# A change to a kernel

A Trainium2 kernel in raw Bass. Each change is traced through the code before it is run; then its result is given, and at the end why.

## The inputs

From the reference program:

~~~python
kernel_name = 'mk_xattn_ffn_d1_seqx_r8_71bc03'
~~~

The reference program's inputs, by name, type and shape:

~~~text
x: float32 [16, 128, 128]
ctx_1024: float32 [16, 128, 128]
L0_xattn_Wq: float32 [8, 64]
L0_xattn_bq: float32 [64]
L0_xattn_Wk: float32 [8, 64]
L0_xattn_bk: float32 [64]
L0_xattn_Wv: float32 [8, 64]
L0_xattn_bv: float32 [64]
L0_xattn_Wo: float32 [1024, 128]
L0_xattn_bo: float32 [128]
L0_ffn_router_w: float32 [128, 8]
L0_ffn_wv: float32 [8, 128, 512]
L0_ffn_sv: float32 [8, 1, 512]
L0_ffn_w: float32 [8, 128, 512]
L0_ffn_s: float32 [8, 1, 512]
L0_ffn_w1: float32 [8, 512, 128]
L0_ffn_s1: float32 [8, 1, 128]
~~~

## The kernel

This version passes the check below. Parts that the changes do not touch are left out, as marked.

~~~python
from contextlib import ExitStack
import concourse.bass as bass
from concourse import mybir
ALU = mybir.AluOpType
ACT = mybir.ActivationFunctionType
AX_X = mybir.AxisListType.X
# ... lines 7 to 13 stand in the diff
NG = NT // G
H = 16
HD = 8
DK = 64
QW = (HD + 1) * H
E = 8
F = 512
FC = F // P
TOP = 2
ROWW = P + 2
TOKENS = NT * P
REGION = TOKENS + P
TILES = (TOP * TOKENS + E * (P - 1)) // P
SPARE = TOP * G
assert SPARE >= TILES - TOP * TOKENS // P
EARLY_G = NG // 2
EARLY = -(-(TOP * TOKENS * EARLY_G // NG - E * (P - 1)) // P)
LEFT = TILES - EARLY
ROWS = E * REGION + SPARE * P
NOWHERE = 1 << 20
XB = 12
EPS = 1e-5
SCALE = DK ** -0.5
def xattn_moe_kernel(nc, x, ctx, Wq, bq, Wk, bk, Wv, bv, Wo, bo, router_w, wv, sv, w, s, w1, s1, out):
    stack = ExitStack()
# ... lines 39 to 47 stand in the diff
        routed = nc.dram_tensor("routed", [ROWS, ROWW], F32, kind="Internal").ap()
        expert_out = nc.dram_tensor("expert_out", [TOP * TOKENS, P], F32, kind="Internal").ap()
        ident = sb("ident", [P, P])
        ones = sb("ones", [P, P])
        before = sb("before", [P, P])
        head_mask = sb("head_mask", [P, H])
        minus_half = sb("minus_half", [P, NT])
        eps = sb("eps", [P, NT])
# ... lines 56 to 58 left out
        tile_edges = sb("tile_edges", [P, E, NT])
# ... lines 60 to 78 left out
        x_sb = sb("x_sb", [P, NT, P])
        ctx_sb = sb("ctx_sb", [P, NT, P])
        ctx_ig = sb("ctx_ig", [P, NT, HD, H])
        stats = sb("stats", [P, NT, 6])
        mv = sb("mv", [P, NT, 2])
        rstd = sb("rstd", [P, NT])
        shift = sb("shift", [P, NT])
        vtmp = sb("vtmp", [P, NT])
        xn = sb("xn", [P, 2, P])
        xnT = sb("xnT", [P, 2, P])
        q_sb = sb("q_sb", [P, 2, HD + 1, H])
# ... lines 90 to 96 stand in the diff
        z0 = sb("z0", [P, 2, P + H])
        z = sb("z", [P, 2, P])
        zT = sb("zT", [P, 2, P])
# ... lines 100 to 105 left out
        dest = sb("dest", [P, NT, TOP])
# ... lines 107 to 123 left out
        over = sb("over", [P, E, NT])
# ... lines 125 to 131 left out
        w_off = sb("w_off", [P, TILES], I32)
        s_off = sb("s_off", [P, TILES], I32)
        row_off = sb("row_off", [P, TILES], I32)
        pad_off = sb("pad_off", [P, E], I32)
        early_end = sb("early_end", [P, 1 + E])
        early = sb("early", [P, E + 1])
# ... lines 138 to 162 stand in the diff
        fin = qk[:, :, :, :].rearrange("p a (q i) s -> p (a q) (i s)", q=2)
        ld_small, ld_wo, ld_bo, ld_router, ld_sv = (sem(n) for n in (
            "ld_small", "ld_wo", "ld_bo", "ld_router", "ld_sv"))
        ld_x = [sem(f"ld_x{g}") for g in range(NG)]
        ld_ctx = [sem(f"ld_ctx{g}") for g in range(NG)]
        ld_wv, ld_wg, ld_gs, ld_w1, ld_s1 = (sem(n) for n in ("ld_wv", "ld_wg", "ld_gs", "ld_w1", "ld_s1"))
        pool_set = sem("pool_set")
        setup_pe, setup_dve, setup_step = sem("setup_pe"), sem("setup_dve"), sem("setup_step")
        ln1_mv, ln1_rstd, ln1_shift = sem("ln1_mv"), sem("ln1_rstd"), sem("ln1_shift")
        ln1_eps = sem("ln1_eps")
        ln1_stats = sem("ln1_stats")
        ctx_turned = sem("ctx_turned")
        xn_ready, xnT_psum, xnT_ready = sem("xn_ready"), sem("xnT_psum"), sem("xnT_ready")
        q_psum, q_ready, qk_ready = sem("q_psum"), sem("q_ready"), sem("qk_ready")
        s_psum, max_ready, s_shifted = sem("s_psum"), sem("max_ready"), sem("s_shifted")
        p_ready, inv_ready = sem("p_ready"), sem("inv_ready")
        pv_ready, z0_ready, z_ready = (sem(n) for n in ("pv_ready", "z0_ready", "z_ready"))
# ... lines 180 to 187 stand in the diff
        rows_ready, xn2T_psum, xn2T_ready, logits_psum = (
            sem(n) for n in ("rows_ready", "xn2T_psum", "xn2T_ready", "logits_psum"))
        logits_shifted, logits_exp, picked_ready, gates_ready, rank_psum, pos_ready = (
            sem(n) for n in ("logits_shifted", "logits_exp", "picked_ready", "gates_ready", "rank_psum", "pos_ready"))
        route_step = sem("route_step")
        scattered = sem("scattered")
        counts_psum, counts_read, table_step, early_ready, pads_known, table_ready, padded = (
            sem(n) for n in ("counts_psum", "counts_read", "table_step", "early_ready", "pads_known", "table_ready", "padded"))
        xs_loaded = [sem(f"xs_loaded{b}") for b in range(XB)]
# ... lines 197 to 218 stand in the diff
                return None
            return t, (AHEAD + j - lag) % 2
        def group_at(g, j, lag):
            if (AHEAD + j - lag) % G:
                return None
            n = g + (AHEAD + j - lag) // G
            return None if isinstance(n, int) and not 0 <= n < NG else (n,)
        def last_group(n):
            return isinstance(n, int) and n == NG - 1
        def second_on(t):
            return not isinstance(t, int) or t >= 2
        def first_on(t):
            return not isinstance(t, int) or t >= 1
        def attention_steps(eng, step):
# ... lines 233 to 238 left out
            for j in range(AHEAD):
                step(NG - 1, j)
        def got_of(t0, many):
            return got[t0 // G][:, t0 % G * TOP * P:(t0 % G + many) * TOP * P].rearrange("p (t n) -> p t n", t=many)
        def values(eng, t, b):
            return eng.tensor_tensor(pv[:, b, :, :].rearrange("p (h i) g -> p h i g", h=H),
                                     probs[:, b, :, :].unsqueeze(2).to_broadcast([P, H, HD, H]),
                                     ctx_ig[:, t, :, :].unsqueeze(1).to_broadcast([P, H, HD, H]), ALU.mult)
        SENT = 16 * G * TOP
        full = (TILES - 3) // XB
        assert TILES - 3 == full * XB
        EARLY_STEPS = 4
        def ffn_steps(eng, ffn):
            for k in range(EARLY_STEPS, XB):
                ffn(0, k)
# ... lines 254 to 260 stand in the diff
                return None
            c = 1 + k + ahead
            if isinstance(i, int) and not 0 <= i * XB + c < TILES:
                return None
            return i * XB + c, c, i
        def uses(i, c):
            return i + (c // XB + 1)
        twice = lambda w: w.unsqueeze(1).to_broadcast([w.shape[0], 2, DK])
# ... lines 269 to 271 left out
        with nc.Block() as block:
            @block.sync
            def _(sp):
                at = [slice(g * G, g * G + G) for g in range(NG)]
                x_t, ctx_t = x.rearrange("t p d -> p t d"), ctx.rearrange("t p d -> p t d")
                sp.dma_start(x_sb[:, at[0], :], x_t[:, at[0], :]).then_inc(ld_x[0], 16)
                for to, frm in SMALL[1::2]:
                    sp.dma_start(to, frm).then_inc(ld_small, 16)
                sp.dma_start(ctx_sb[:, at[0], :], ctx_t[:, at[0], :]).then_inc(ld_ctx[0], 16)
                for g in range(1, NG):
                    sp.dma_start(x_sb[:, at[g], :], x_t[:, at[g], :]).then_inc(ld_x[g], 16)
                for g in range(1, NG):
                    sp.dma_start(ctx_sb[:, at[g], :], ctx_t[:, at[g], :]).then_inc(ld_ctx[g], 16)
                sp.wait_ge(ld_ctx[NG - 1], 16)
                sp.dma_start(g_sb[:, :].rearrange("p (e f) -> p e f", e=E), w.rearrange("e d f -> d e f")).then_inc(ld_wg, 16)
                sp.dma_start(g_scale[:, :], s.rearrange("e a f -> (e a f)").partition_broadcast(P)).then_inc(ld_gs, 16)
                sp.dma_start(w1_sb[:, :].rearrange("p (e c n) -> p e c n", e=E, c=FC),
                             w1.rearrange("e (c p) n -> p e c n", p=P)).then_inc(ld_w1, 16)
                sp.dma_start(v_sb[:, :].rearrange("p (e f) -> p e f", e=E), wv.rearrange("e d f -> d e f")).then_inc(ld_wv, 16)
                sp.wait_ge(setup_pe, 3)
                sp.dma_start(s1_sb[:, :], s1.rearrange("e a n -> (e a n)").partition_broadcast(P)).then_inc(ld_s1, 16)
                def load(i, c):
# ... lines 294 to 296 left out
                    sp.dma_start(xs[:, c, :], routed[bass.ds(r0, P), :]).then_inc(xs_loaded[c], 16)
                sp.wait_ge(early_ready, 1)
# ... lines 299 to 302 left out
                for e in range(E):
                    r0 = sp.value_load(pad_off[0:1, e:e + 1], min_val=0, max_val=ROWS - P)
                    sp.dma_start(routed[bass.ds(r0, P), :], pad_rows[:, :]).then_inc(padded, 16)
                sp.wait_ge(table_ready, 1)
# ... lines 307 to 316 left out
                for b in range(XB):
                    sp.wait_ge(y_sent[b], 16 * len(range(b, TILES, XB)))
                pairs = expert_out.rearrange("(t p k) d -> p t (k d)", p=P, k=TOP)
                out_rows = out.rearrange("t p d -> p t d")
                for n, (t0, many) in enumerate(CHUNKS):
                    sp.dma_start(got_of(t0, many), pairs[:, t0:t0 + many, :]).then_inc(got_rows[n], 16)
                for n, (t0, many) in enumerate(CHUNKS):
                    sp.wait_ge(fin_ready, n + 1)
                    sp.dma_start(out_rows[:, t0:t0 + many, :], x_sb[:, t0:t0 + many, :]).then_inc(stored, 16)
                sp.wait_ge(stored, 16 * len(CHUNKS))
            @block.gpsimd
            def _(pool):
# ... lines 329 to 364 left out
                for g in range(NG):
# ... lines 366 to 368 left out
                    at = slice(g * G, g * G + G)
                    pool.wait_ge(ln1_mv, g * G + G)
                    pool.tensor_tensor(vtmp[:, at], mv[:, at, 1], eps[:, at], ALU.add).then_inc(ln1_eps, 1)
                    pool.wait_ge(ln1_eps, g + 1)
                    pool.tensor_tensor(rstd[:, at], vtmp[:, at], minus_half[:, at], ALU.pow).then_inc(ln1_rstd, 1)
# ... lines 374 to 378 left out
                def step(g, j):
                    a = tile_at(g, j, 1)
                    if a:
                        t, b = a
                        if t in (0, G):
                            pool.wait_ge(ctx_turned, 1 if t == 0 else NG)
                        pool.wait_ge(p_ready, t + 1)
# ... lines 386 to 396 stand in the diff
                    if (g, j) == (NG - 1, G - 1):
                        second_rstd(NG - 1)
                    for lag in sends(0):
                        if a := group_at(g, j, lag):
# ... lines 401 to 407 left out
                            for m in range(done, sends(n)[lag]):
                                pool.indirect_dma_start(
                                    out=routed[:, :],
                                    out_offset=bass.IndirectOffsetOnAxis(ap=pos[:, m % TOP, m // TOP:m // TOP + 1], axis=0),
# ... lines 412 to 415 left out
                for t in range(TILES):
                    pool.wait_ge(yo_ready, t + 1)
                    pool.indirect_dma_start(
# ... lines 419 to 421 left out
                        bounds_check=last_dest, oob_is_err=False).then_inc(y_sent[t % XB], 16)
            @block.scalar
            def _(act):
# ... lines 425 to 434 left out
                def turn(g):
                    at = slice(g * G, g * G + G)
                    act.wait_ge(ld_ctx[g], 16)
                    nc.scalar.copy(ctx_ig[:, at, :, :],
                                   ctx_sb[:, at, :].rearrange("p t (h i) -> p t i h", h=H)).then_inc(ctx_turned, 1)
                def load_gelu():
                    nc.scalar.activation(pause_act[:, :], eps[:, 0:1], ACT.Gelu_apprx_tanh)
                def step(g, j):
                    if a := tile_at(g, j, -2):
# ... lines 444 to 448 left out
                        nc.scalar.activation(xn[:, b, :], x_sb[:, t, :], ACT.Identity, scale=rstd[:, bass.ds(t, 1)],
                                             bias=shift[:, bass.ds(t, 1)]).then_inc(xn_ready, 1)
                    if a := tile_at(g, j, -1):
# ... lines 452 to 455 left out
                        nc.scalar.copy(q_sb[:, b, :, :].rearrange("p i h -> p (i h)"), bank[1][:, 0:QW]).then_inc(q_ready, 1)
# ... lines 457 to 462 left out
                    for n, turns in enumerate(((-1, 0), (-1, 3), (0, 0), (0, 1))):
                        if isinstance(g, int) and (g, j) == turns:
# ... lines 465 to 474 left out
                    if a := group_at(g, j, LOGITS):
                        n, = a
                        act.wait_ge(logits_shifted, n + 1)
# ... lines 478 to 501 stand in the diff
                        if second_on(t):
                            act.wait_ge(q_psum, t - 1)
                        nc.scalar.copy(xnT[:, b, :], bank[0][:, 0:P]).then_inc(xnT_ready, 1)
                    if a := group_at(g, j, PLACES):
# ... lines 506 to 511 left out
                        for k in range(TOP):
                            nc.scalar.copy(rows[:, :, k, 0:P], xn2[:, :, :]).then_inc(rows_ready, 1)
                        nc.scalar.copy(rows_i[:, :, :, P], dest[:, bass.ds(n * G, G), :]).then_inc(meta_ready, 1)
                    if a := tile_at(g, j, 2):
                        t, b = a
                        act.wait_ge(zT_psum, t + 1)
                        if second_on(t):
                            act.wait_ge(o_psum, t - 1)
                        nc.scalar.copy(zT[:, b, :], bank[4][:, 0:P]).then_inc(zT_ready, 1)
                    if a := tile_at(g, j, 2):
                        t, b = a
                        act.wait_ge(o_psum, t + 1)
                        nc.scalar.copy(x_sb[:, t, :], bank[5][:, 0:P]).then_inc(x2_ready, 1)
                    if a := group_at(g, j, NORM):
# ... lines 526 to 528 left out
                        nc.scalar.copy(xn2T[:, :, :].rearrange("p t n -> p (t n)"), bank[6][:, :]).then_inc(xn2T_ready, 1)
                    if a := group_at(g, j, PLACES):
                        n, = a
# ... lines 532 to 544 stand in the diff
                        if second_on(t):
# ... lines 546 to 557 stand in the diff
                step(NG - 1, 3)
                ffn(0, -2)
                step(NG, 1)
# ... lines 561 to 570 stand in the diff
            @block.tensor
            def _(pe):
                pe.sem_inc(logits_psum, 1)
                pe.sem_inc(xn2T_psum, 1)
                def keep_warm(many):
                    for _ in range(many):
                        nc.tensor.matmul(bank[7][:, 0:P], ident[:, :], ident[:, :], start=True, stop=True)
# ... lines 578 to 580 left out
                nc.tensor.transpose(bank[0][0:DK, 0:HD + 1], q9[:, :], ident[0:HD + 1, 0:HD + 1])
                nc.tensor.transpose(bank[0][0:DK, 16:17 + HD], k9[:, :], ident[0:HD + 1, 0:HD + 1])
                nc.tensor.transpose(bank[0][:, 32:33 + HD], v9[:, :], ident[0:HD + 1, 0:HD + 1]).then_inc(setup_pe, 1)
# ... lines 584 to 590 left out
                def value_product():
# ... lines 592 to 594 left out
                    many = 2 * HD + 1
                    for c in range(HD):
                        mm = nc.tensor.matmul(bank[4][:, c * many:(c + 1) * many], wo_sb[:, c, :], wv2[:, :],
                                              start=True, stop=True)
                    mm.then_inc(setup_pe, 1)
                def value_turned():
                    pe.wait_ge(setup_dve, 5)
                    nc.tensor.transpose(bank[5][:, 0:P], o_projT[:, :], ident[:, :])
                    nc.tensor.transpose(bank[5][0:HD, P:2 * P], out_biasT[:, :], ident[:, :]).then_inc(setup_pe, 1)
                def step(g, j):
# ... lines 605 to 617 left out
                    if a := group_at(g, j, LOGITS):
# ... lines 619 to 623 left out
                        for m in range(G):
                            mm = nc.tensor.matmul(bank[7][:, m * E:m * E + E], xn2T[:, m, :], router[:, :],
                                                  start=True, stop=True)
                        mm.then_inc(logits_psum, 1)
                    if a := tile_at(g, j, -2):
# ... lines 629 to 632 left out
                        nc.tensor.transpose(bank[0][:, 0:P], xn[:, b, :], ident[:, :]).then_inc(xnT_psum, 1)
                        if isinstance(t, int) and t < 2:
                            keep_warm(2)
                    if a := tile_at(g, j, 0):
# ... lines 637 to 642 left out
                        for i in range(HD):
                            mm = nc.tensor.matmul(bank[2 + b][:, 0:H * H], ident[:, :], qk[:, b, i, :],
                                                  start=False, stop=(i == HD - 1))
                        mm.then_inc(s_psum, 1)
# ... lines 647 to 649 left out
                    if a := tile_at(g, j, 2):
# ... lines 651 to 657 left out
                        nc.tensor.transpose(bank[4][:, 0:P], z[:, b, :], ident[:, :]).then_inc(zT_psum, 1)
                    if a := tile_at(g, j, 2):
                        t, b = a
                        pe.wait_ge(zT_ready, t + 1)
                        if first_on(t):
                            pe.wait_ge(x2_ready, t)
                        nc.tensor.matmul(bank[5][:, 0:P], zT[:, b, :], o_proj[:, :], start=True, stop=False)
                        nc.tensor.matmul(bank[5][:, 0:P], ones[0:HD + 1, :], out_bias[:, :], start=False, stop=False)
                        nc.tensor.matmul(bank[5][:, 0:P], ident[:, :], x_sb[:, t, :], start=False, stop=True).then_inc(o_psum, 1)
                    if a := group_at(g, j, NORM):
                        n, = a
                        pe.wait_ge(xn2T_ready, n + 1)
                        for m in range(G):
                            pe.wait_ge(xn2_ready, n * G + (m + 1))
                            mm = nc.tensor.transpose(bank[6][:, m * P:m * P + P], xn2[:, m, :], ident[:, :])
                        mm.then_inc(xn2T_psum, 1)
                    if isinstance(g, int) and (g, j) == (-1, 3):
                        value_turned()
                    if isinstance(g, int) and (g, j) == (0, G - 1):
                        pe.wait_ge(ld_router, 16)
                    if isinstance(g, int) and (g, j) == (NG - 1, 0):
# ... lines 679 to 686 left out
                    nc.tensor.matmul(rank, ones[:, :], carry[:, :].unsqueeze(1).to_broadcast([P, G, E]),
                                     start=False, stop=True).then_inc(rank_psum, 1)
                def counts(groups):
                    pe.wait_ge(carry_ready, groups)
                    nc.tensor.matmul(bank[7][:, 128:128 + E], ones[:, :], carry[:, :], start=True, stop=True).then_inc(counts_psum, 1)
# ... lines 692 to 704 stand in the diff
                        if isinstance(t, int) and t < 2:
                            at = weights_of(i, t, c)
                    if a := ffn_tile(i, k, 2, stages):
# ... lines 708 to 750 stand in the diff
                step(NG - 1, 3)
                ffn(0, -2)
                ffn(0, -1)
                step(NG, 1)
                step(NG, 2)
                ffn(0, 0)
# ... lines 757 to 763 stand in the diff
            @block.vector
            def _(dve):
# ... lines 766 to 783 left out
                def shifts(g):
                    at = slice(g * G, g * G + G)
                    dve.wait_ge(ln1_rstd, g + 1)
                    dve.wait_ge(ln1_mv, g * G + G)
                    v.scalar_tensor_tensor(shift[:, at], mv[:, at, 0], -1.0, rstd[:, at], ALU.mult, ALU.mult).then_inc(ln1_shift, 1)
# ... lines 789 to 794 left out
                for a in range(2):
                    at = slice(a * DK, a * DK + DK)
# ... lines 797 to 803 left out
                v.tensor_tensor(q_proj[:, :, :], bank[1][:, 0:HD + 1].unsqueeze(2).to_broadcast([P, HD + 1, H]),
                                head_mask[:, :].unsqueeze(1).to_broadcast([P, HD + 1, H]), ALU.mult).then_inc(setup_dve, 1)
                v.tensor_scalar(q_bias[:, :, :], bank[1][:, 16:17 + HD].unsqueeze(2).to_broadcast([P, HD + 1, H]),
                                SCALE, None, ALU.mult).then_inc(setup_dve, 1)
# ... lines 808 to 814 left out
                def output_projection():
# ... lines 816 to 818 left out
                    v.tensor_copy(sv_col[:, :], bank[6][:, 0:E * FC]).then_inc(sv_ready, 1)
                CHAIN = 13
                def step(g, j):
                    def wide(x):
                        return x.unsqueeze(2).to_broadcast
                    def normalised():
# ... lines 825 to 830 left out
                        if stats_of:
                            t, b = stats_of
                            dve.wait_ge(x2_ready, t + 1)
# ... lines 834 to 843 left out
                        if out_of:
# ... lines 845 to 848 left out
                            v.tensor_tensor(z[:, b, :].rearrange("p (h i) -> p h i", h=H),
                                            z0[:, b, 0:P].rearrange("p (h i) -> p h i", h=H),
                                            rowinv[:, b, :].unsqueeze(2).to_broadcast([P, H, HD]), ALU.mult).then_inc(z_ready, 1)
                    if a := tile_at(g, j, 0):
# ... lines 853 to 858 left out
                        v.tensor_tensor(qk[:, b, :, :].rearrange("p i (h g) -> p i h g", h=H),
                                        q_sb[:, b, 0:HD, :].unsqueeze(3).to_broadcast([P, HD, H, H]),
                                        ctx_ig[:, t, :, :].unsqueeze(2).to_broadcast([P, HD, H, H]),
                                        ALU.mult).then_inc(qk_ready, 1)
# ... lines 863 to 873 left out
                    if a := tile_at(g, j, 1):
                        t, b = a
                        dve.wait_ge(max_ready, t + 1)
                        if second_on(t):
# ... lines 878 to 880 left out
                        if isinstance(t, int) and t == 0:
                            for n in range(1, NG):
# ... lines 883 to 897 stand in the diff
                        n, = a
                        dve.wait_ge(rstd2_ready, n + 1)
                        v.scalar_tensor_tensor(shift2[:, :], mv2[:, :, 0], -1.0, rstd2[:, :],
                                               ALU.mult, ALU.mult).then_inc(shift2_ready, 1)
                        dve.wait_ge(shift2_ready, n + 1)
# ... lines 903 to 910 stand in the diff
                            v.max(top8[:, m, :], logits[:, m, :]).then_inc(route_step, 1)
                        dve.wait_ge(route_step, n * CHAIN + 4)
                        v.tensor_tensor(r2[:, :, 0:E], logits, wide(top8[:, :, 0])([P, G, E]), ALU.subtract)
                        v.tensor_tensor(r2[:, :, E:], top8[:, :, 0:TOP], wide(top8[:, :, 0])([P, G, TOP]),
                                        ALU.subtract).then_inc(logits_shifted, 1)
# ... lines 916 to 923 left out
                    if a := group_at(g, j, PLACES):
# ... lines 925 to 936 left out
                        v.tensor_tensor(slot_of[:, :, :, :], pick[:, :, :, :],
                                        slot[:, :, :].unsqueeze(1).to_broadcast([P, TOP, G, E]), ALU.mult).then_inc(route_step, 1)
# ... lines 939 to 942 left out
                        v.tensor_tensor(gates[:, :, :], r3[:, :, E:], wide(r_inv[:, :])([P, G, TOP]), ALU.mult).then_inc(gates_ready, 1)
# ... lines 944 to 970 left out
                def early_table():
                    at = slice(0, EARLY)
# ... lines 973 to 977 left out
                    v.scalar_tensor_tensor(row_off[:, at], tile_no[:, at, 0], float(P), tile_row[:, at],
                                           ALU.mult, ALU.add).then_inc(early_ready, 1)
                def left_table():
                    table(v.tensor_scalar(early_end[:, 1:], tile_end[:, :], float(EARLY), None, ALU.min))
                    table(v.tensor_tensor(early[:, 0:E], early_end[:, 1:], early_end[:, 0:E], ALU.subtract))
                    table(v.scalar_tensor_tensor(edges_left[:, :, :], early[:, 0:E].unsqueeze(2).to_broadcast([P, E, NT]),
                                                 float(P), tile_edges[:, :, :], ALU.mult, ALU.add))
                    table(v.tensor_tensor(jump_left[:, :], early[:, 1:], early[:, 0:E], ALU.subtract))
                    table(v.tensor_scalar(jump_left[:, :], jump_left[:, :], float(P), float(REGION), ALU.mult, ALU.add))
# ... lines 987 to 990 left out
                late = slice(EARLY, TILES)
                def late_tiles():
                    table(v.tensor_tensor(over[:, :, :], in_bank.unsqueeze(2).to_broadcast([P, E, NT]),
                                          edges_left[:, :, :], ALU.is_gt))
                    table(v.tensor_reduce(n_tiles[:, :], over[:, :, :], AX_X, ALU.add))
                    table(v.scalar_tensor_tensor(jump[:, :], n_tiles[:, :], -float(P), jump_left[:, :], ALU.mult, ALU.add))
                def late_rows():
# ... lines 998 to 1025 stand in the diff
                        dve.wait_ge(y_psum, t + 1)
                        v.scalar_tensor_tensor(yo[:, c % XB, :], bank[6][:, 0:P], xs[:, c % XB, P + 1:P + 2],
                                               s1_sb[:, bass.ds(off, P)], ALU.mult, ALU.mult).then_inc(yo_ready, 1)
                attention_steps(dve, step)
                step(NG - 1, 2)
                step(NG - 1, 3)
                ffn(0, -3)
                step(NG, 0)
                left_table()
# ... lines 1035 to 1052 stand in the diff
                for n, (t0, many) in enumerate(CHUNKS):
                    dve.wait_ge(got_rows[n], 16)
                    two = got_of(t0, many).rearrange("p t (k d) -> p t k d", k=TOP)
                    first = t0 % G * P
                    part = fin[:, t0 // G, first:first + many * P].rearrange("p (t d) -> p t d", t=many)
                    v.tensor_tensor(part, two[:, :, 0, :], two[:, :, 1, :], ALU.add).then_inc(pair_sum, 1)
                    dve.wait_ge(pair_sum, n + 1)
                    at = x_sb[:, t0:t0 + many, :]
                    v.tensor_tensor(at, at, part, ALU.add).then_inc(fin_ready, 1)
# ... lines 1062 to 1076 left out
    for i, (shape, dtype) in enumerate(_OUTS):
# ... lines 1078 to 1083 left out
~~~

## The check

Each version is built for the chip and then run in the instruction-level simulator with its race detector on. The run must end, and the outputs must be finite and agree with the reference within bounds. A version can fail by a data race, a semaphore race, a deadlock, NaN or inf, wrong values, a read of memory that it has not written, or a refusal by the build. The simulator fills memory that was never written with NaN and refuses most reads of bytes that still belong to an earlier tile. The race detector takes semaphore waits and drains, with what follows from them, as order. Queue order serves between TensorE's matmuls and transposes, except in the row-tile case below; on another engine it does not order a compute instruction's write after an earlier compute instruction's read, whatever the distance. It also counts as data races, when nothing orders them, two engines on one PSUM bank and 32-partition quadrant, reads included; two matmuls from different row tiles of one tiling mode into one bank and quadrant; and two Pool instructions in which different Q7 cores both read or both write the same 16 partitions, the cores being counted from each operand's start partition. A wait on an engine's compute instruction covers its earlier compute instructions. Most reads of SBUF or PSUM bytes last written under another tensor's name are refused, padding included.

## Change 1, to the kernel above

~~~diff
--- before.py
+++ after.py
@@ -7,7 +7,6 @@
 F32 = mybir.dt.float32
 I32 = mybir.dt.int32
 U32 = mybir.dt.uint32
-F32R = mybir.dt.float32r
 P = 128
 NT = 16
 G = 4
@@ -39,9 +38,6 @@
     with stack:
         def sb(name, shape, dt=F32):
             return stack.enter_context(nc.sbuf_tensor(name, shape, dt))
-        def before_next(name, shape, dt):
-            with nc.sbuf_tensor(name, shape, dt) as t:
-                return t
         def sem(name):
             return stack.enter_context(nc.semaphore(name))
         bank = [stack.enter_context(nc.psum_tensor(f"bank{i}", [P, 512], F32)) for i in range(8)]
@@ -90,7 +86,6 @@
         qk = sb("qk", [P, 2, HD, H * H])
         neg_max = sb("neg_max", [P, 2, H])
         shifted = sb("shifted", [P, 2, H, H])
-        xsT_parts = before_next("xsT_parts", [P, 2, 2, P], F32R)
         sums_in = sb("sums_in", [P, 2, P + H, H])
         rowinv = sb("rowinv", [P, 2, H])
         pv, probs = sums_in[:, :, 0:P, :], sums_in[:, :, P:P + H, :]
@@ -138,25 +133,19 @@
         edges_left = sb("edges_left", [P, E, NT])
         jump_left = sb("jump_left", [P, E])
         left_no = sb("left_no", [P, LEFT])
-        g_lo = before_next("g_lo", [P, E * F], F32R)
         g_sb = sb("g_sb", [P, E * F])
-        v_lo = before_next("v_lo", [P, E * F], F32R)
         v_sb = sb("v_sb", [P, E * F])
-        v_hi = before_next("v_hi", [P, E * F], F32R)
         g_scale = sb("g_scale", [P, E * F])
-        g_hi = sb("g_hi", [P, E * F], F32R)
         w1_sb = sb("w1_sb", [P, E * F])
         xs = sb("xs", [P, XB, ROWW])
+        xsT = sb("xsT", [P, 2, P])
         yo = sb("yo", [P, XB, P])
         sv_rows = sb("sv_rows", [E * FC, P])
         sv_col = sb("sv_col", [P, E * FC])
         s1_sb = wo_sb[:, :, :].rearrange("p c n -> p (c n)")
-        xsT_hi, xsT_lo = xsT_parts[:, 0, :, :], xsT_parts[:, 1, :, :]
         ctx_flat = ctx_sb[:, :, :].rearrange("p t n -> p (t n)")
         act_sb = ctx_flat[:, 0:2 * F].rearrange("p (b n) -> p b n", b=2)
         hid = ctx_flat[:, 2 * F:4 * F].rearrange("p (b n) -> p b n", b=2)
-        ig_flat = ctx_ig[:, :, :, :].rearrange("p t i h -> p (t i h)")
-        hidT = ig_flat[:, 0:2 * F].rearrange("p (b n) -> p b n", b=2)
         xs_i = xs[:, :, :].bitcast(I32)
         got = [sums_in[:, g // 2, (g % 2) * (P // 2):(g % 2 + 1) * (P // 2), :].rearrange("p m g -> p (m g)")
                for g in range(NG)]
@@ -180,8 +169,6 @@
         zT_psum, zT_ready, o_psum, x2_ready = (sem(n) for n in ("zT_psum", "zT_ready", "o_psum", "x2_ready"))
         sv_ready = sem("sv_ready")
         st2_ready, w1_scaled, g_scaled = sem("st2_ready"), sem("w1_scaled"), sem("g_scaled")
-        g_hi_ready, v_hi_ready = sem("g_hi_ready"), sem("v_hi_ready")
-        g_lo_ready, v_lo_ready = sem("g_lo_ready"), sem("v_lo_ready")
         mv2_ready, eps2_ready, rstd2_ready, shift2_ready = (
             sem(n) for n in ("mv2_ready", "eps2_ready", "rstd2_ready", "shift2_ready"))
         xn2_ready, carry_ready, meta_ready = sem("xn2_ready"), sem("carry_ready"), sem("meta_ready")
@@ -197,22 +184,18 @@
         y_sent = [sem(f"y_sent{b}") for b in range(XB)]
         xsT_psum, xsT_ready, gate_psum, val_psum = (
             sem(n) for n in ("xsT_psum", "xsT_ready", "gate_psum", "val_psum"))
-        act_ready, hid_ready, hidT_psum, hidT_ready = (
-            sem(n) for n in ("act_ready", "hid_ready", "hidT_psum", "hidT_ready"))
-        xsT_lo_ready = sem("xsT_lo_ready")
-        y_psum, yo_ready = sem("y_psum"), sem("yo_ready")
+        act_ready, hid_ready, y_psum, yo_ready = (sem(n) for n in ("act_ready", "hid_ready", "y_psum", "yo_ready"))
         CHUNKS = [(0, 4), (4, 4), (8, 4), (12, 2), (14, 2)]
         got_rows = [sem(f"got_rows{n}") for n in range(len(CHUNKS))]
         pair_sum, fin_ready, stored = sem("pair_sum"), sem("fin_ready"), sem("stored")
         POOL_SET, EPS_SET = 16, 7
-        HALF, PART = E * F // 2, E * F // NG
         SHARE = E * FC // (G * (NG - 2))
         AHEAD = 2
         NORM, LOGITS, PLACES = 7, 8, 9
         def sends(n):
             return {9: 2, 10: G * TOP if n == EARLY_G - 1 else 5, 11: G * TOP}
-        GATES_REST = (0, 0, 0, 0, 2, 1, 1, 2, 2)
-        assert sum(GATES_REST) == E
+        GATES_SCALED = (0, 0, 0, 0, 2, 1, 1, 2, 2)
+        assert sum(GATES_SCALED) == E
         def tile_at(g, j, lag):
             t = g * G + (AHEAD + j - lag)
             if isinstance(t, int) and not 0 <= t < NT:
@@ -254,7 +237,7 @@
             with eng.Fori(1, full) as i:
                 for k in range(XB):
                     ffn(i, k)
-            for k in range(3):
+            for k in range(2):
                 ffn(full, k)
         def ffn_tile(i, k, ahead, stages):
             if ahead not in stages:
@@ -386,11 +369,13 @@
                         if second_on(t):
                             pool.wait_ge(z0_ready, t - 1)
                         values(pool, t, b).then_inc(pv_ready, 1)
-                    first, last = (sum(GATES_REST[n] for n in range(len(GATES_REST)) if n < AHEAD + G * g + j + d) for d in (0, 1))
+                    first, last = (sum(GATES_SCALED[n] for n in range(len(GATES_SCALED)) if n < AHEAD + G * g + j + d) for d in (0, 1))
                     for c in range(first, last):
                         cols = slice(c * F, c * F + F)
-                        pool.wait_ge(g_hi_ready, c // (E // 2) + 1)
-                        pool.tensor_tensor(g_lo[:, cols], g_sb[:, cols], g_hi[:, cols], ALU.subtract).then_inc(g_lo_ready, 1)
+                        if c == 0:
+                            pool.wait_ge(ld_wg, 16)
+                            pool.wait_ge(ld_gs, 16)
+                        pool.tensor_tensor(g_sb[:, cols], g_sb[:, cols], g_scale[:, cols], ALU.mult).then_inc(g_scaled, 1)
                     if a := group_at(g, j, NORM - 1):
                         if not last_group(a[0]):
                             second_rstd(a[0])
@@ -478,24 +463,14 @@
                         nc.scalar.activation(r3[:, :, :], r2[:, :, :], ACT.Exp).then_inc(logits_exp, 1)
                     if isinstance(g, int) and (g, j) in ((NG - 1, AHEAD), (NG, AHEAD)):
                         load_gelu()
-                    a = tile_at(g, j, 1)
-                    if isinstance(g, int) and a and a[0] in (2, 3):
-                        part = (2, 3).index(a[0])
-                        half = slice(part * HALF, part * HALF + HALF)
-                        act.wait_ge(g_scaled, part + 1)
-                        nc.scalar.copy(g_hi[:, half], g_sb[:, half]).then_inc(g_hi_ready, 1)
                     if not isinstance(g, int):
                         share = (g - 1) * (G * SHARE) + j * SHARE
                         for c in range(SHARE):
                             chunk = w1_sb[:, bass.ds((share + c) * P, P)]
                             nc.scalar.activation(chunk, chunk, ACT.Copy, scale=sv_col[:, bass.ds(share + c, 1)]).then_inc(w1_scaled, 1)
-                        at = bass.ds(share * P, SHARE * P)
-                        nc.scalar.copy(v_hi[:, at], v_sb[:, at]).then_inc(v_hi_ready, 1)
                     elif (g, j) == (0, G - 1):
                         act.wait_ge(ld_w1, 16)
                         act.wait_ge(sv_ready, 1)
-                        act.wait_ge(ld_wv, 16)
-                        act.wait_ge(g_scaled, 2)
                     if a := tile_at(g, j, -2):
                         t, b = a
                         act.wait_ge(xnT_psum, t + 1)
@@ -532,13 +507,13 @@
                         rows, gates = rows_of[last_group(n)], gates_of[last_group(n)]
                         act.wait_ge(gates_ready, n + 1)
                         nc.scalar.copy(rows[:, :, :, P + 1], gates[:, :, :]).then_inc(meta_ready, 1)
-                def ffn(i, k, stages=(2, 1, 0, -1)):
+                def ffn(i, k, stages=(2, 1, 0)):
                     if a := ffn_tile(i, k, 2, stages):
                         t, c, _ = a
                         act.wait_ge(xsT_psum, t + 1)
                         if second_on(t):
                             act.wait_ge(val_psum, t - 1)
-                        nc.scalar.copy(xsT_hi[:, c % 2, :], bank[0][:, 0:P]).then_inc(xsT_ready, 1)
+                        nc.scalar.copy(xsT[:, c % 2, :], bank[0][:, 0:P]).then_inc(xsT_ready, 1)
                     if a := ffn_tile(i, k, 1, stages):
                         t, c, _ = a
                         act.wait_ge(gate_psum, t + 1)
@@ -546,12 +521,6 @@
                             act.wait_ge(hid_ready, t - 1)
                         nc.scalar.activation(act_sb[:, c % 2, :], bank[1 + c % 2][:, :],
                                              ACT.Gelu_apprx_tanh).then_inc(act_ready, 1)
-                    if a := ffn_tile(i, k, 0, stages):
-                        t, c, _ = a
-                        act.wait_ge(hidT_psum, t + 1)
-                        if second_on(t):
-                            act.wait_ge(y_psum, t - 1)
-                        nc.scalar.copy(hidT[:, c % 2, :], bank[5][:, :]).then_inc(hidT_ready, 1)
                 attention_steps(act, step)
                 step(NG - 1, 2)
                 ffn(0, -3)
@@ -561,10 +530,10 @@
                 ffn(0, -1)
                 ffn(0, 0, stages=(2,))
                 step(NG, 2)
-                ffn(0, 0, stages=(1, 0))
+                ffn(0, 0, stages=(1,))
                 ffn(0, 1, stages=(2,))
                 step(NG, 3)
-                ffn(0, 1, stages=(1, 0))
+                ffn(0, 1, stages=(1,))
                 ffn(0, 2)
                 ffn(0, 3)
                 ffn_steps(act, ffn)
@@ -692,13 +661,13 @@
                 found = {}
                 def weights_of(i, t, c):
                     return found.pop(c) if c in found else pe.value_load(w_off[0:1, bass.ds(t, 1)], min_val=0, max_val=(E - 1) * F)
-                def ffn(i, k, stages=(2, 1, 0, -1)):
+                def ffn(i, k, stages=(2, 1, 0)):
                     if a := ffn_tile(i, k, 1, stages):
                         t, c, _ = a
                         if isinstance(t, int) and t == 0:
                             pe.wait_ge(early_ready, 1)
-                            pe.wait_ge(g_lo_ready, E)
-                            pe.wait_ge(v_lo_ready, NG - 1)
+                            pe.wait_ge(ld_wv, 16)
+                            pe.wait_ge(g_scaled, E)
                             pe.wait_ge(w1_scaled, E * FC)
                         if isinstance(t, int) and t == EARLY:
                             pe.wait_ge(table_ready, 1)
@@ -708,43 +677,33 @@
                         t, c, r = a
                         pe.wait_ge(xs_loaded[c % XB], uses(r, c) * 16)
                         if first_on(t):
-                            pe.wait_ge(xsT_lo_ready, t)
+                            pe.wait_ge(xsT_ready, t)
                         nc.tensor.transpose(bank[0][:, 0:P], xs[:, c % XB, 0:P], ident[:, :]).then_inc(xsT_psum, 1)
                     if a := ffn_tile(i, k, 1, stages):
                         t, c, _ = a
                         if not isinstance(t, int) or t >= 2:
                             at = weights_of(i, t, c)
-                        pe.wait_ge(xsT_lo_ready, t + 1)
+                        pe.wait_ge(xsT_ready, t + 1)
                         if second_on(t):
                             pe.wait_ge(hid_ready, t - 1)
-                        for psum, hi, lo, ready in ((bank[1 + c % 2], g_hi, g_lo, gate_psum),
-                                                    (bank[3 + c % 2], v_hi, v_lo, val_psum)):
-                            nc.tensor.matmul(psum[:, :], xsT_hi[:, c % 2, :], hi[:, bass.ds(at, F)], start=True, stop=False)
-                            nc.tensor.matmul(psum[:, :], xsT_hi[:, c % 2, :], lo[:, bass.ds(at, F)], start=False, stop=False)
-                            nc.tensor.matmul(psum[:, :], xsT_lo[:, c % 2, :], hi[:, bass.ds(at, F)], start=False, stop=True).then_inc(ready, 1)
+                        for psum, weights, ready in ((bank[1 + c % 2], g_sb, gate_psum), (bank[3 + c % 2], v_sb, val_psum)):
+                            for n in range(FC):
+                                mm = nc.tensor.matmul(psum[:, n * P:n * P + P], weights[:, bass.ds(at + n * P, P)],
+                                                      xsT[:, c % 2, :], start=True, stop=True)
+                            mm.then_inc(ready, 1)
                     if not isinstance(i, int):
-                        if k + 2 < XB:
+                        if k + 1 < XB:
                             found[c] = at
-                    if a := ffn_tile(i, k, -1, stages):
+                    if a := ffn_tile(i, k, 0, stages):
                         t, c, _ = a
                         y_at = weights_of(i, t, c)
-                        pe.wait_ge(hidT_ready, t + 1)
+                        pe.wait_ge(hid_ready, t + 1)
                         if first_on(t):
                             pe.wait_ge(yo_ready, t)
                         for n in range(FC):
-                            mm = nc.tensor.matmul(bank[6][:, 0:P], hidT[:, c % 2, n * P:n * P + P],
+                            mm = nc.tensor.matmul(bank[6][:, 0:P], hid[:, c % 2, n * P:n * P + P],
                                                   w1_sb[:, bass.ds(y_at + n * P, P)], start=(n == 0), stop=(n == FC - 1))
                         mm.then_inc(y_psum, 1)
-                    if a := ffn_tile(i, k, 0, stages):
-                        t, c, _ = a
-                        pe.wait_ge(hid_ready, t + 1)
-                        if isinstance(t, int) and t == 0:
-                            pe.wait_ge(x2_ready, NT)
-                        else:
-                            pe.wait_ge(hidT_ready, t)
-                        for n in range(FC):
-                            mm = nc.tensor.transpose(bank[5][:, n * P:n * P + P], hid[:, c % 2, n * P:n * P + P], ident[:, :])
-                        mm.then_inc(hidT_psum, 1)
                 attention_steps(pe, step)
                 step(NG - 1, 2)
                 ffn(0, -3)
@@ -757,7 +716,7 @@
                 places(NG - 1)
                 ffn(0, 1, stages=(2, 1))
                 counts(NG)
-                ffn(0, 1, stages=(-1, 0))
+                ffn(0, 1, stages=(0,))
                 ffn(0, 2)
                 ffn(0, 3)
                 ffn_steps(pe, ffn)
@@ -883,15 +842,8 @@
                                 shifts(n)
                         if isinstance(t, int) and t == 1:
                             output_projection()
-                        for half, at in enumerate((2, 3)):
-                            if isinstance(t, int) and t == at:
-                                cols = slice(half * HALF, half * HALF + HALF)
-                                dve.wait_ge(ld_wg, 16)
-                                dve.wait_ge(ld_gs, 16)
-                                v.tensor_tensor(g_sb[:, cols], g_sb[:, cols], g_scale[:, cols], ALU.mult).then_inc(g_scaled, 1)
                         if isinstance(t, int) and t == NT - 2:
                             early_counts()
-                            values_rest(NG - 2, 2)
                         if isinstance(t, int) and t == NT - 1:
                             early_table()
                     if a := group_at(g, j, NORM):
@@ -903,8 +855,6 @@
                     if a := group_at(g, j, LOGITS):
                         n, = a
                         logits = bank[7][:, 0:G * E].rearrange("p (t e) -> p t e", t=G)
-                        if not isinstance(g, int):
-                            values_rest(g - 1)
                         dve.wait_ge(logits_psum, n + 2)
                         v.memset(pause_dve[:, 1:2], 0.0)
                         for m in range(G):
@@ -998,28 +948,17 @@
                     jumps_of(late, LEFT)
                     v.scalar_tensor_tensor(row_off[:, late], left_no[:, :], float(P), tile_row[:, late],
                                            ALU.mult, ALU.add).then_inc(table_ready, 1)
-                def values_rest(part, many=1):
-                    at = bass.ds(part * PART, many * PART)
-                    dve.wait_ge(v_hi_ready, (part + many) * (G * (NG - 2) // NG))
-                    v.tensor_tensor(v_lo[:, at], v_sb[:, at], v_hi[:, at], ALU.subtract).then_inc(v_lo_ready, 1)
-                def ffn(i, k, stages=(2, 1, 0, -1)):
-                    if a := ffn_tile(i, k, 2, stages):
-                        t, c, _ = a
-                        dve.wait_ge(xsT_ready, t + 1)
-                        if second_on(t):
-                            dve.wait_ge(val_psum, t - 1)
-                        v.tensor_tensor(xsT_lo[:, c % 2, :], bank[0][:, 0:P], xsT_hi[:, c % 2, :],
-                                        ALU.subtract).then_inc(xsT_lo_ready, 1)
+                def ffn(i, k, stages=(2, 1, 0)):
                     if a := ffn_tile(i, k, 1, stages):
                         t, c, _ = a
                         dve.wait_ge(val_psum, t + 1)
                         dve.wait_ge(act_ready, t + 1)
                         if second_on(t):
-                            dve.wait_ge(hidT_psum, t - 1)
+                            dve.wait_ge(y_psum, t - 1)
                         v.tensor_tensor(hid[:, c % 2, :], bank[3 + c % 2][:, :], act_sb[:, c % 2, :],
                                         ALU.mult).then_inc(hid_ready, 1)
-                    if a := ffn_tile(i, k, -1, stages):
-                        t, c, r = a
+                    if a := ffn_tile(i, k, 0, stages):
+                        t, c, _ = a
                         if isinstance(t, int) and t == 0:
                             dve.wait_ge(ld_s1, 16)
                         off = dve.value_load(s_off[0:1, bass.ds(t, 1)], min_val=0, max_val=(E - 1) * P)
@@ -1029,24 +968,22 @@
                 attention_steps(dve, step)
                 step(NG - 1, 2)
                 step(NG - 1, 3)
-                ffn(0, -3)
                 step(NG, 0)
                 left_table()
                 ffn(0, -2)
                 step(NG, 1)
                 ffn(0, -1)
-                ffn(0, 0, stages=(2,))
                 step(NG, 2)
-                ffn(0, 0, stages=(-1,))
+                ffn(0, 0, stages=(1,))
                 step(NG, 3)
-                ffn(0, 1, stages=(2,))
+                ffn(0, 0, stages=(0,))
                 pads()
-                ffn(0, 0, stages=(1,))
+                ffn(0, 1, stages=(1,))
                 late_tiles()
-                ffn(0, 1, stages=(1, -1))
-                ffn(0, 2, stages=(2,))
+                ffn(0, 1, stages=(0,))
+                ffn(0, 2, stages=(1,))
                 experts_of(late, LEFT)
-                ffn(0, 2, stages=(1, -1))
+                ffn(0, 2, stages=(0,))
                 late_rows()
                 ffn(0, 3)
                 ffn_steps(dve, ffn)
~~~

### Trace

1. The diff, in order.
 - Header: F32R, `before_next`, the hi/lo tensors, `hidT`, `ig_flat` go; `xsT` [P, 2, P] is added.
 - Semaphores: `g_hi_ready`, `v_hi_ready`, `g_lo_ready`, `v_lo_ready`, `hidT_psum`, `hidT_ready`, `xsT_lo_ready` go.
 - `ffn_steps`: tail of 3 trips becomes 2.
 - Pool: scales `g_sb` by `g_scale` in 8 pieces, `g_scaled` +1 each.
 - ACT: loses the `g_hi`, `v_hi`, `hidT` copies; writes `xsT`.
 - PE: gate and value products swap operands, banks 1 to 4; the y product moves from stage -1 to stage 0, bank 6; the `hid` transposes into bank 5 go.
 - DVE: loses `g_sb` scaling, `values_rest`, `xsT_lo`; yo moves to stage 0; the opening call order changes.

2. Arithmetic of the new layout. `psum[:, n*P:n*P+P]` is weights.T @ xsT, so features lie on partitions and tokens in columns. `hid` keeps that shape, and `hid[:, c % 2, n*P:n*P+P]` as stationary operand gives tokens by features-summed output against `w1_sb`, the same product as before. Each quarter of a bank has `start=True, stop=True`; the Trainium skill's PSUM page says `first_mm` clears bits and not data, so the four quarters keep their values. The layout holds.

3. Trips. TILES = (4096 + 1016)//128 = 39, full = 36//12 = 3. `c = 1 + k + ahead`. Stage 2 ends at i=2, k=11: 24+14 = 38. Stage 1 reaches 38 at i=3, k=0. Stage 0 reaches 37 at k=0 and 38 at k=1. Two tail trips cover every tile.

4. Weights. Pool's counts sum to E = 8, and PE waits `g_scaled, E` before the first gate product. Pool waits `ld_wg` and `ld_gs` at c == 0. `v_sb` is covered by `pe.wait_ge(ld_wv, 16)`, `w1_sb` by `w1_scaled, E * FC`. The removed ACT waits on `ld_wv` and `g_scaled` guarded only copies that are gone.

5. Rings in steady state. Does anything overwrite `xsT` early? ACT for t waits `val_psum, t - 1`, that is, tile t-2 consumed. PE's transpose into bank 0 waits `xsT_ready, t`. Banks 1+c%2 and 3+c%2 wait `hid_ready, t - 1`, after hid t-2, which itself waited `act_ready`. `hid` waits `y_psum, t - 1`. Bank 6 between y products waits `yo_ready, t`. All of these close.

6. `weights_of` in the Fori body: stage 1 at k stores found[k+2] when k+1 < 12, and stage 0 at k+1 asks for c = k+2. At k = 0 stage 0 asks for c = 1, which is loaded fresh. This closes.

7. The opening on PE. The unchanged calls are `step(NG-1,3)`, `ffn(0,-2)`, `ffn(0,-1)`, `step(NG,1)`, `step(NG,2)`, `ffn(0,0)`. With default stages (2, 1, 0), `ffn(0,-1)` gives stage 2 t=2, stage 1 t=1, stage 0 c = 1-1+0 = 0, so t=0. Thus the y product of tile 0 now runs here: it waits `hid_ready, 1`, skips the yo wait because first_on(0) is false, and writes `bank[6][:, 0:P]` with `y_psum` to 1. In the former order, stage -1 had c = -1 here and y of tile 0 came in `ffn(0,0)`, after `step(NG,2)`.

8. Who else uses bank 6? NORM = 7: at j = 1, (2+1-7) = -4, so n = g-1. In `step(NG,1)` n = 3, the last group. PE then waits `xn2T_ready, 4` and `xn2_ready` 13 to 16 and transposes into `bank[6][:, m*P:m*P+P]` for m = 0..3. The m = 0 transpose covers columns 0:P, exactly y of tile 0. No printed wait in that block names `yo_ready`.

9. The reader. DVE's new order is `step(NG,0)`, `left_table()`, `ffn(0,-2)` (hid t=0), `step(NG,1)`, `ffn(0,-1)` (hid t=1, then yo t=0). The yo instruction waits `y_psum, 1` and reads `bank[6][:, 0:P]`. That wait covers the y matmul only; PE's NORM transposes follow it in PE order and are not covered.

10. Could another wait order the two accesses? For read before write, PE would need a semaphore raised by or after DVE's yo; the NORM waits are `xn2T_ready`, 4, which the previous group's copy of bank 6 raises, and `xn2_ready`, tied to the last group's normalisation. DVE's part of that normalisation lies in its `step(NG,1)`, before yo in program order. Nothing after yo feeds them: tile t=1's y waits `yo_ready, 1` only in PE's `ffn(0,0)`. For write before read, DVE's hid t=1 waits only `val_psum, 2`, `act_ready, 2`. `act_ready, 2` comes from ACT's `ffn(0,-1)`, which may sit after ACT's `step(NG,1)`, where ACT copies bank 6 into `xn2T`. That ACT order stands partly in the listing and partly in the diff. If it does, the transposes precede the read by a chain and the read finds xn2T values instead of y: wrong data, on every schedule. If it does not, write and read are unordered.

11. ACT's order needs settling. Hunk `-478` shows ACT's calls after `ffn(0,-3)`; the listing prints `step(NG - 1, 3)`, `ffn(0, -2)`, `step(NG, 1)`, then diff lines start at `ffn(0, -1)`. So ACT's `step(NG,1)` does precede its gelu of tile 1. ACT's NORM copy of bank 6 waits for the transposes (its wait lines are left out), and gelu t=1 follows on the ACT queue with `act_ready` 2. A wait on a compute instruction covers its engine's earlier compute instructions, so DVE's yo of tile 0, behind hid t=1's `act_ready, 2`, comes after both the transposes and ACT's copy. The chain therefore likely orders the pair as write, ACT read, DVE read.

12. With that chain there is no unordered access on bank 6: y matmul, then NORM transposes in TensorE order, then ACT's copy, then DVE's yo. The next bank 6 write is y of tile 1, waiting `yo_ready, 1`. The value DVE multiplies is the m = 0 block of transposed normalised rows of the last group, finite but not tile 0's y. Tile 0's 128 rows of `expert_out` come out wrong.

13. Does a hang come first? PE's y t=0 needs hid t=0, from DVE's `ffn(0,-2)`, which needs gelu t=0, from ACT's `ffn(0,-2)`, all before any `step(NG,1)`. No cycle appears there. SBUF use falls, and the new operands are fp32 in legal memories.

14. Forecast: tile 0's y is overwritten in bank 6 by the last group's transposes before DVE takes it. The overwrite is certain by PE program order against DVE order, and step 11's chain through `act_ready` orders the accesses, so wrong values rank ahead of a reported race.

Verdict before the run: it gives wrong values (chance of passing: 4 in 100).

### Result

The version was refused by the build.

~~~text
AssertionError: a register-held lhsT / LDWEIGHTS address is not supported with float32 operands
  line 1017, in kernel: xattn_moe_kernel(nc, *args)
  line 540, in xattn_moe_kernel: @block.tensor
  line 711, in _: ffn(0, -2)
  line 691, in ffn: mm = nc.tensor.matmul(psum[:, n * P:n * P + P], weights[:, bass.ds(at + n * P, P)],
~~~

## Trying a fix

Line 691 of the message is `mm = nc.tensor.matmul(...)`, reached from `ffn(0, -2)`. The change made `weights[:, bass.ds(at + n * P, P)]` the stationary operand. `at` is a register from `weights_of`, `g_sb` and `v_sb` are float32, and the build refuses that pair. The `w1_sb` product passes its register offset as moving operand. A repair can make the weights moving and `xsT[:, c % 2, :]` stationary. Then `hid` has tokens on partitions, so turns through bank 5 and `hidT` must return; static weight copies would need more traffic and semaphores. Steps 7 to 9 show a second fault: tile 0's y enters bank 6 before the last group's transposes. It can be moved behind `step(NG, 2)`. The split weights stay out.

~~~diff
--- before.py
+++ after.py
@@ -140,4 +140,5 @@
         xs = sb("xs", [P, XB, ROWW])
         xsT = sb("xsT", [P, 2, P])
+        hidT = sb("hidT", [P, 2, F])
         yo = sb("yo", [P, XB, P])
         sv_rows = sb("sv_rows", [E * FC, P])
@@ -186,4 +187,5 @@
             sem(n) for n in ("xsT_psum", "xsT_ready", "gate_psum", "val_psum"))
         act_ready, hid_ready, y_psum, yo_ready = (sem(n) for n in ("act_ready", "hid_ready", "y_psum", "yo_ready"))
+        hidT_psum, hidT_ready = sem("hidT_psum"), sem("hidT_ready")
         CHUNKS = [(0, 4), (4, 4), (8, 4), (12, 2), (14, 2)]
         got_rows = [sem(f"got_rows{n}") for n in range(len(CHUNKS))]
@@ -522,4 +524,10 @@
                         nc.scalar.activation(act_sb[:, c % 2, :], bank[1 + c % 2][:, :],
                                              ACT.Gelu_apprx_tanh).then_inc(act_ready, 1)
+                    if a := ffn_tile(i, k, 0, stages):
+                        t, c, _ = a
+                        act.wait_ge(hidT_psum, t + 1)
+                        if second_on(t):
+                            act.wait_ge(y_psum, t - 1)
+                        nc.scalar.copy(hidT[:, c % 2, :], bank[5][:, :]).then_inc(hidT_ready, 1)
                 attention_steps(act, step)
                 step(NG - 1, 2)
@@ -531,8 +539,8 @@
                 ffn(0, 0, stages=(2,))
                 step(NG, 2)
-                ffn(0, 0, stages=(1,))
+                ffn(0, 0, stages=(1, 0))
                 ffn(0, 1, stages=(2,))
                 step(NG, 3)
-                ffn(0, 1, stages=(1,))
+                ffn(0, 1, stages=(1, 0))
                 ffn(0, 2)
                 ffn(0, 3)
@@ -688,8 +696,6 @@
                             pe.wait_ge(hid_ready, t - 1)
                         for psum, weights, ready in ((bank[1 + c % 2], g_sb, gate_psum), (bank[3 + c % 2], v_sb, val_psum)):
-                            for n in range(FC):
-                                mm = nc.tensor.matmul(psum[:, n * P:n * P + P], weights[:, bass.ds(at + n * P, P)],
-                                                      xsT[:, c % 2, :], start=True, stop=True)
-                            mm.then_inc(ready, 1)
+                            nc.tensor.matmul(psum[:, :], xsT[:, c % 2, :], weights[:, bass.ds(at, F)],
+                                             start=True, stop=True).then_inc(ready, 1)
                     if not isinstance(i, int):
                         if k + 1 < XB:
@@ -699,8 +705,14 @@
                         y_at = weights_of(i, t, c)
                         pe.wait_ge(hid_ready, t + 1)
+                        if isinstance(t, int) and t == 0:
+                            pe.wait_ge(x2_ready, NT)
+                        for n in range(FC):
+                            mm = nc.tensor.transpose(bank[5][:, n * P:n * P + P], hid[:, c % 2, n * P:n * P + P], ident[:, :])
+                        mm.then_inc(hidT_psum, 1)
+                        pe.wait_ge(hidT_ready, t + 1)
                         if first_on(t):
                             pe.wait_ge(yo_ready, t)
                         for n in range(FC):
-                            mm = nc.tensor.matmul(bank[6][:, 0:P], hid[:, c % 2, n * P:n * P + P],
+                            mm = nc.tensor.matmul(bank[6][:, 0:P], hidT[:, c % 2, n * P:n * P + P],
                                                   w1_sb[:, bass.ds(y_at + n * P, P)], start=(n == 0), stop=(n == FC - 1))
                         mm.then_inc(y_psum, 1)
@@ -710,7 +722,8 @@
                 step(NG - 1, 3)
                 ffn(0, -2)
-                ffn(0, -1)
+                ffn(0, -1, stages=(2, 1))
                 step(NG, 1)
                 step(NG, 2)
+                ffn(0, -1, stages=(0,))
                 ffn(0, 0)
                 places(NG - 1)
@@ -955,5 +968,5 @@
                         dve.wait_ge(act_ready, t + 1)
                         if second_on(t):
-                            dve.wait_ge(y_psum, t - 1)
+                            dve.wait_ge(hidT_psum, t - 1)
                         v.tensor_tensor(hid[:, c % 2, :], bank[3 + c % 2][:, :], act_sb[:, c % 2, :],
                                         ALU.mult).then_inc(hid_ready, 1)
@@ -973,6 +986,7 @@
                 ffn(0, -2)
                 step(NG, 1)
-                ffn(0, -1)
+                ffn(0, -1, stages=(1,))
                 step(NG, 2)
+                ffn(0, -1, stages=(0,))
                 ffn(0, 0, stages=(1,))
                 step(NG, 3)
~~~

Every register-held float32 weight is now a moving operand, as `w1_sb` already is. Bank 5, `hid` and `hidT` are reused only behind `hidT_ready`, `hidT_psum` and `y_psum`. `hidT` takes 4 KiB per partition where `g_hi` freed 16 KiB. Tile 0's y follows the last group's logits, whose left-out wait likely covers the bank 6 copy. The main risk is a deadlock in the reordered opening, where ACT's first `hidT` copy waits for PE past `step(NG, 2)`; no cycle appears. Chance of passing: 77 in 100.

The patched version passed the check.

The pass confirms that the build takes register-held float32 weights as moving operand and that the reordered opening neither hangs nor races in the simulator; the patched version was not run on a chip. The patch cures the refusal. It gives up the operand swap and the dropped turns, and PE now waits for `hidT_ready` right after them. The bank 6 hunks rest partly on a left-out wait and were not tested alone.

## Why change 1 failed

The rule comes from the message: the build takes no register-held lhsT, the second argument of `nc.tensor.matmul`, with float32 operands. Before the change `hi[:, bass.ds(at, F)]` and `lo[:, bass.ds(at, F)]` were the moving operand. The lhsT was `xsT_hi[:, c % 2, :]` or `xsT_lo[:, c % 2, :]`, where c is a Python integer even inside the Fori.

On a chip. The build refuses this version, so no program exists and nothing reaches a chip.

The trace in hindsight. Step 13 is the miss: "the new operands are fp32 in legal memories". It tested dtype and memory and never the kind of address. Step 2 worked through the swap for shapes and accumulation flags, not for addresses, and ended "The layout holds". Step 1 had already recorded that the gate and value products swap operands. The printed diff shows `bass.ds(at, F)` on the third argument before and `bass.ds(at + n * P, P)` on the second after; every lhsT in the printed matmuls of the earlier version was addressed by Python integers.

The fault in bank 6 (steps 7 to 12) stands on the printed order, but no run showed it: the build stopped first. That it would show as wrong values is likely, resting on step 11's chain. The patched version does not have it, because PE issues tile 0's y after `step(NG, 2)`, behind the last group's transposes. The counts in steps 3, 4 and 6 hold. Step 11 cites the wrong hunk: `-478` is inside ACT's `step`, while ACT's opening calls stand in hunks `-546` and `-561` and in the listing between them; the order it reads off is right.

To carry over. When a change swaps the two operands of a float32 matmul, check whether the new lhsT has a register-held offset such as `bass.ds(at, ...)` from `value_load`, because the build accepted that on the moving operand and refused it on the stationary one.
